# A change to a kernel

A Trainium2 kernel in raw Bass. Each change is traced through the code before it is run; then its result is given, and at the end why.

## The inputs

From the reference program:

~~~python
kernel_name = 'mk_adaln_d2_jaxref_r8_8c3f34'
~~~

The reference program's inputs, by name, type and shape:

~~~text
L0_attn_x: float32 [1, 2048, 128]
L0_attn_Wq: float32 [128, 128]
L0_attn_bq: float32 [128]
L0_attn_Wk: float32 [128, 128]
L0_attn_bk: float32 [128]
L0_attn_Wv: float32 [128, 128]
L0_attn_bv: float32 [128]
L0_ffn_cn_w1: float32 [128, 128]
L0_ffn_cn_b1: float32 [128]
L0_ffn_cn_w2: float32 [128, 64]
L0_ffn_cn_b2: float32 [64]
L0_ffn_cn_w3: float32 [64, 32]
L0_ffn_cn_b3: float32 [32]
L0_ffn_cn_w4: float32 [32, 1]
L0_ffn_cn_b4: float32 [1]
L0_ffn_gc_w1: float32 [128, 64]
L0_ffn_gc_b1: float32 [64]
L0_ffn_gc_w2: float32 [64, 32]
L0_ffn_gc_b2: float32 [32]
L0_ffn_gc_w3: float32 [32, 1]
L0_ffn_gc_b3: float32 [1]
L0_ffn_adaptive_range: float32 [1]
L0_c: float32 [1, 128]
L0_wmod: float32 [128, 768]
L1_attn_W_qkv: float32 [128, 384]
L1_attn_b_qkv: float32 [384]
L1_attn_W_proj: float32 [128, 128]
L1_attn_b_proj: float32 [128]
L1_ffn_w_router: float32 [8, 128]
L1_ffn_w_fc: float32 [8, 64, 128]
L1_ffn_w_proj: float32 [8, 128, 64]
L1_c: float32 [1, 128]
L1_wmod: float32 [128, 768]
~~~

## The kernel

This version passes the check below. Parts that the changes do not touch are left out, as marked.

~~~python
from contextlib import ExitStack
import concourse.bass as bass
from concourse import mybir
P = 128
C = 512
TPC = C // P
ALU = mybir.AluOpType
ACT = mybir.ActivationFunctionType
AX = mybir.AxisListType
F32 = mybir.dt.float32
BF16 = mybir.dt.bfloat16
LN_EPS = 1e-5
GATE_FLOOR = 0.25
MASKED = -1e30
CYCLES = 3
HEAD_DIM_L1 = 8
EXPERTS = 8
BAND_EDGES = (-2.1972245773362196, -1.0986122886681098, 1.7346010553881064, 2.9444389791664403)
BAND_STEPS = (2.0, 7.0, 2.5)
BAND_BASE = 6.0
BAND_UNIT = 0.1
def build(nc, x, Wq, bq, Wk, bk, Wv, bv, cn_w1, cn_b1, cn_w2, cn_b2, cn_w3, cn_b3, cn_w4, cn_b4,
          gc_w1, gc_b1, gc_w2, gc_b2, gc_w3, gc_b3, adaptive_range, c0, wmod0,
          W_qkv, b_qkv, W_proj, b_proj, w_router, w_fc, w_proj, c1, wmod1, out):
    _, S, D = x.shape
    T = S // P
    G = S // C
# ... lines 28 to 31 left out
    with ExitStack() as ctx:
        def sb(name, shape, dt=F32):
            return ctx.enter_context(nc.sbuf_tensor(name, shape, dt))
        def sem(name):
            return ctx.enter_context(nc.semaphore(name))
        xres = sb("xres", [P, T, D])
        ybuf = sb("ybuf", [P, 3, S])
        yT = ybuf[:, 0, :]
        yT_last = ybuf[:, 2, :]
# ... lines 41 to 44 left out
        ident = sb("ident", [P, P])
# ... lines 46 to 73 left out
        gb0_diag = sb("gb0_diag", [P, P])
# ... lines 75 to 101 left out
        cpl_a = sb("cpl_a", [P, 1])
        cpl_b = sb("cpl_b", [P, 1])
# ... lines 104 to 119 left out
        st = sb("st", [P, 4 * T, 6])
# ... lines 121 to 123 left out
        nrm = sb("nrm", [P, G, TPC, P])
# ... lines 125 to 135 left out
        mult = sb("mult", [P, S], BF16)
# ... lines 137 to 144 left out
        vT = qT
        q1T = qT
        a1 = scores[:, 0, :].rearrange("p (r u t) -> p r u t", r=2, u=2)
        th = scores[:, 1, :].rearrange("p (r u t) -> p r u t", r=2, u=2)
        cpl = band[:, 0:2, :].rearrange("p b t -> p (b t)").bitcast(F32).rearrange("p (r u t) -> p r u t", r=2, u=2)
        gain = band[:, 2:4, :].rearrange("p b t -> p (b t)").bitcast(F32).rearrange("p (r u t) -> p r u t", r=2, u=2)
# ... lines 151 to 165 left out
        sc4 = ctx.enter_context(nc.psum_tensor("sc4", [P, 4, C], F32))
        turn2 = ctx.enter_context(nc.psum_tensor("turn2", [P, 2, C], F32))
        b6 = ctx.enter_context(nc.psum_tensor("b6", [P, C], F32))
        b7 = ctx.enter_context(nc.psum_tensor("b7", [P, C], F32))
        bank = [sc4[:, i, :] for i in range(4)] + [turn2[:, i, :] for i in range(2)] + [b6[:, :], b7[:, :]]
# ... lines 171 to 195 left out
        dve_chain = sem("dve_chain")
# ... lines 197 to 199 left out
        stats_ready = sem("stats_ready")
        rstd_ready = sem("rstd_ready")
        norm_ready = sem("norm_ready")
# ... lines 203 to 218 left out
        h2_psum = [sem(f"h2_psum{r}") for r in range(2)]
        h2_ready = [sem(f"h2_ready{r}") for r in range(2)]
        h3_psum = [sem(f"h3_psum{r}") for r in range(2)]
        h3_ready = [sem(f"h3_ready{r}") for r in range(2)]
        z_psum = [sem(f"z_psum{r}") for r in range(2)]
        th_ready = [sem(f"th_ready{r}") for r in range(2)]
        y_ready = [sem(f"y_ready{r}") for r in range(2)]
        tw_psum = sem("tw_psum")
        tw_ready = sem("tw_ready")
        ctx_ready = sem("ctx_ready")
        gc_psum = sem("gc_psum")
        gc_ready = sem("gc_ready")
        gain_ready = sem("gain_ready")
        ffnT_psum = sem("ffnT_psum")
        q1_ready = sem("q1_ready")
        bn_done = sem("bn_done")
        s1_psum = sem("s1_psum")
        s1_ready = sem("s1_ready")
        signs_ready = sem("signs_ready")
        max1_ready = sem("max1_ready")
        bands_done = sem("bands_done")
        exp1_done = sem("exp1_done")
        p1T_psum = sem("p1T_psum")
        p1T_ready = sem("p1T_ready")
        attn1_psum = sem("attn1_psum")
# ... lines 244 to 256 left out
        def nchunks(i):
            return (i + TPC) // TPC
        def first_chunk(i):
            return sum(nchunks(j) for j in range(i))
        def width(i, c):
            return min(C, (i + 1) * P - c * C)
        SRING = 4
        REST = ((0, 3), (0, 4), (0, 5), (1, 0), (1, 1), (1, 3), (1, 4))
        KV_JOBS = (("k", 0, 2), ("v", 0, 3), ("q", 0, 0), ("k", 1, 1), ("v", 1, 2), ("k", 2, 3), ("k", 3, 4),
                   ("v", 2, 5), ("v", 3, 4), ("q", 1, 7), ("q", 2, 6), ("q", 3, 7))
        HALF = 2 * C
        HALVES = S // HALF
        TWIST_BANK = (6, 5, 7, 1)
        CONTEXT_BANK = 7
        FFN_OUT_BANK = (0, 1, 4, 5)
        LAST_LN_BANK = [bank[b] for b in (0, 2, 3, 7)]
        LOGIT_BANK = 1
        FC_BANK = (2, 3, 6)
        OUT_BANK = (4, 7)
        PICK_BANK = (0, 5)
        ONEHOT_PARTS = ((0, 8), (8, 12), (12, 16))
        def onehot_psum(h):
            a, b = ONEHOT_PARTS[h]
            at = (0, 2 * P, 2 * P)[h]
            return oh_ps[min(h, 1)][0:EXPERTS, at:at + (b - a) * P]
        QKV_JOBS = 4 * G
        def chunk_of(r, u):
            return 2 * (1 - r) + u
        def tiles_ahead(i):
            if i + 2 < 2 * TPC:
                return [i + 2]
            return [i + 1] if 2 * TPC <= i + 1 < T else []
        SIDE_STEPS = QKV_JOBS + G - 1 - 5
        def side_bank(j):
            return bank[4 + j] if j < 4 else bank[4]
        x_t = x.rearrange("a (t p) d -> p (a t) d", p=P)
        out_t = out.rearrange("a (t p) d -> p (a t) d", p=P)
        def col(w):
            return w.rearrange("(p a) -> p a", a=1)
# ... lines 296 to 334 left out
        FFN_LOADS = 19
        @block.gpsimd
        def _(pool):
# ... lines 338 to 354 left out
            def ln_rstd(ph, g):
                n = ph * G + g
                s = slice(n * TPC, (n + 1) * TPC)
                pool.wait_ge(stats_ready, n + 1)
                pool.tensor_scalar(veps[:, s], mv[:, s, 1], LN_EPS, None, ALU.add).then_inc(pool_chain, 1)
                pool.wait_ge(pool_chain, n + (3 if ph == 0 else 4))
                pool.tensor_tensor(rstd[:, s], veps[:, s], neghalf[:, :], ALU.pow).then_inc(rstd_ready, 1)
            for g in range(G):
# ... lines 363 to 378 left out
            for g in range(G):
                pool.wait_ge(norm_ready, g + 1)
                pool.tensor_tensor(xres[:, g * TPC:(g + 1) * TPC, :], xres[:, g * TPC:(g + 1) * TPC, :],
                                   add0_row[:, :].unsqueeze(1).to_broadcast([P, TPC, P]),
                                   ALU.add).then_inc(res_biased, 1)
            for g in range(G):
                ln_rstd(1, g)
            for g in range(G):
                ln_rstd(2, g)
            def place_query(j, u):
                pool.tensor_copy(qbuf[:, u, :], q1T[:, bass.ds(j * P, P)]).then_inc(q1_ready, 1)
            def next_query(j, u):
                pool.wait_ge(s1_psum, (j - 1) * HALVES)
                place_query(j, u)
            def last_rstd(g):
                s = slice(3 * T, 3 * T + TPC)
                pool.wait_ge(stats_ready, g + (3 * G + 1))
                pool.tensor_tensor(veps[:, s], mv[:, s, 1], epsilon[:, :], ALU.add).then_inc(pool_chain, 1)
                pool.wait_ge(pool_chain, g + (3 * G + 4))
                pool.tensor_tensor(rstd[:, s], veps[:, s], neghalf[:, :], ALU.pow).then_inc(rstd_ready, 1)
                pool.tensor_copy(xres[:, bass.ds(g * TPC, TPC), :], attended[:, :, :]).then_inc(res_biased, 1)
            pool.wait_ge(kv_ready, 3)
            place_query(0, 0)
            place_query(1, 1)
            pool.wait_ge(wvp_ready, 1)
            for g in range(G):
                pool.wait_ge(norm_ready, 2 * G + g + 1)
                pool.tensor_tensor(xres[:, g * TPC:(g + 1) * TPC, :], xres[:, g * TPC:(g + 1) * TPC, :],
                                   add1_row[:, :].unsqueeze(1).to_broadcast([P, TPC, P]),
                                   ALU.add).then_inc(res_biased, 1)
            def negate_max(j, u):
                pool.wait_ge(max1_ready, j + 1)
                pool.tensor_tensor(negmax1[:, u:u + 1], max1[:, u:u + 1], minus_unit[:, :], ALU.mult)\
                  .then_inc(bands_done, 1)
            next_query(2, 0)
            negate_max(0, 0)
            next_query(3, 1)
            negate_max(1, 1)
            pool.wait_ge(kv_ready, len(KV_JOBS))
# ... lines 418 to 433 left out
        def _(act):
# ... lines 435 to 441 left out
            act.wait_ge(ld_c, 32)
            nc.scalar.activation(tanh_c[:, :], c_col[:, :], ACT.Tanh, scale=0.5).then_inc(tanh_c_ready, 1)
            act.wait_ge(w0T_psum, 1)
            nc.scalar.activation(wqkvT0[:, 0:2, :], bank[0].rearrange("p (n e) -> p n e", n=4)[:, 0:2, :],
                                 ACT.Copy).then_inc(w0T_ready, 1)
            def affine(dst, g, src, layer, shift, scale):
                return nc.scalar.activation(dst[:, g * C:(g + 1) * C], src, ACT.Identity,
                                            bias=modc[:, layer, shift:shift + 1],
                                            scale=modp[:, layer, scale:scale + 1])
            def fetch_side(j):
# ... lines 452 to 463 left out
                else:
                    ins = nc.scalar.activation(kT[:, g * C:(g + 1) * C], src, ACT.Identity, bias=bqk0[:, 1:2])
                ins.then_inc(side_ready, 1)
            act.wait_ge(mod_ready, 1)
            for j in range(4):
                fetch_side(j)
            def exp_tile(i):
                act.wait_ge(negmax_ready, i + 1)
                if i >= 3:
                    act.wait_ge(attn_psum, i - 2)
                for c in range(nchunks(i)):
                    w = width(i, c)
                    nc.scalar.activation(probs0[i % 3][:, c * C:c * C + w],
                                         bank[(first_chunk(i) + c) % SRING][:, 0:w], ACT.Exp,
                                         bias=negmax[:, i:i + 1],
                                         accum_out=rs[:, i, c:c + 1]).then_inc(exp_done, 1)
# ... lines 480 to 492 left out
            def fetch_twisted(k):
                act.wait_ge(tw_psum, k + 1)
                nc.scalar.activation(vT[:, k * C:(k + 1) * C], bank[TWIST_BANK[k]], ACT.Copy).then_inc(tw_ready, 1)
            def gelu1(r, u, cyc):
                act.wait_ge(h1_psum[r], cyc * 2 + (u + 1))
                nc.scalar.activation(a1[:, r, u, :], bank[2 * r + u], ACT.Gelu, bias=cb1[:, :])\
                  .then_inc(h1_ready[r], 1)
            def gelu2(r, cyc):
                act.wait_ge(h2_psum[r], cyc + 1)
                nc.scalar.activation(a2[:, r, :], bank[4 + r], ACT.Gelu, bias=cb2[:, :]).then_inc(h2_ready[r], 1)
            def gelu3(r, cyc):
                act.wait_ge(h3_psum[r], cyc + 1)
                nc.scalar.activation(a3[:, r, :], bank[4 + r][0:2 * H3, :], ACT.Gelu, bias=cb3[:, :])\
                  .then_inc(h3_ready[r], 1)
            def tanh_z(r, cyc):
                for u in range(2):
                    act.wait_ge(z_psum[r], cyc * 2 + (u + 1))
                    nc.scalar.activation(th[:, r, u, :], bank[(6, 2)[r] + u], ACT.Tanh, bias=cb4h[:, :], scale=0.5)\
                  .then_inc(th_ready[r], 1)
            fetch_twisted(0)
            fetch_twisted(1)
# ... lines 514 to 530 left out
            def cycle_act(cyc):
                gelu3(1, cyc)
                gelu2(0, cyc)
                tanh_z(1, cyc)
                gelu3(0, cyc)
                tanh_z(0, cyc)
            with act.Fori(0, CYCLES - 1) as cyc:
                cycle_act(cyc)
                for r, u in ((1, 0), (1, 1), (0, 0)):
                    gelu1(r, u, cyc + 1)
                gelu2(1, cyc + 1)
                gelu1(0, 1, cyc + 1)
            cycle_act(CYCLES - 1)
            nc.scalar.activation(warm[:, :], ones[:, 0:1], ACT.Exp)
            def fetch_scores(j, u, h):
                act.wait_ge(s1_psum, j * HALVES + (h + 1))
                nc.scalar.activation(scores[:, u, h * HALF:(h + 1) * HALF], sc4[:, 2 * h:2 * h + 2, :]
                                     .rearrange("p b t -> p (b t)"), ACT.Copy).then_inc(s1_ready, 1)
            def sign_part(u, edge, a, b):
                return nc.scalar.activation(sign[:, u, edge, a:b], scores[:, u, a:b], ACT.Sign,
                                            bias=edge_bias[:, edge:edge + 1], scale=SCALE1)
            def first_norm_affine(g):
                act.wait_ge(lnT_psum, g + 1)
                affine(hT, g, bank[6 + g % 2], 1, 0, 1).then_inc(lnT_ready, 1)
            def fetch_kv(n):
                what, g, b = KV_JOBS[n]
                act.wait_ge(kv_psum, n + 1)
                if what == "v":
                    ins = nc.scalar.activation(v[:, g * TPC:(g + 1) * TPC, :],
                                               bank[b].rearrange("p (t e) -> p t e", t=TPC), ACT.Copy)
                else:
                    ins = nc.scalar.activation((q1T if what == "q" else kT)[:, g * C:(g + 1) * C], bank[b],
                                               ACT.Identity, bias=bqkv1[:, "qk".index(what):"qk".index(what) + 1])
                ins.then_inc(kv_ready, 1)
            first_norm_affine(0)
            for n in range(3):
                fetch_kv(n)
            first_norm_affine(1)
            fetch_kv(3)
            fetch_kv(4)
            first_norm_affine(2)
            first_norm_affine(3)
            fetch_scores(0, 0, 0)
            fetch_kv(5)
            fetch_kv(6)
            fetch_scores(0, 0, 1)
            for n in range(7, 11):
                fetch_kv(n)
            def exponentiate(j, u):
                act.wait_ge(bands_done, j + 1)
                nc.scalar.activation(probs[:, u, :], probs[:, u, :], ACT.Exp, bias=negmax1[:, u:u + 1],
                                     scale=BAND_UNIT * SCALE1, accum_out=rsum1[:, u:u + 1]).then_inc(exp1_done, 1)
            def attend_act(j, u, scores_too=True, meanwhile=((), ()), exp=True):
                if exp:
                    exponentiate(j, u)
# ... lines 586 to 598 left out
                if scores_too:
                    ins.then_inc(signs_ready, 1)
            for h in range(HALVES):
                fetch_scores(1, 1, h)
# ... lines 603 to 612 left out
            def last_affine(g):
                act.wait_ge(lnT_psum, G + g + 1)
                affine(hT, g, LAST_LN_BANK[g], 1, 3, 4).then_inc(lnT_ready, 1)
            def relu(n):
                act.wait_ge(fc_psum, n + 1)
                nc.scalar.activation(relu_h[n % 3], bank[FC_BANK[n % 3]], ACT.Relu).then_inc(relu_ready, 1)
            def fetch_onehot(h):
                a, b = ONEHOT_PARTS[h]
                act.wait_ge(ohT_psum, h + 1)
                nc.scalar.activation(ohT[:, a * P:b * P], onehot_psum(h), ACT.Copy).then_inc(ohT_ready, 1)
            attend_act(T - 4, 0)
            attend_act(T - 3, 1)
# ... lines 625 to 630 left out
            def square(n):
                act.wait_ge(picked_ready, n + 1)
                if n >= 2 * TPC:
                    act.wait_ge(moe_psum, n - 2 * TPC + 1)
                nc.scalar.activation(act2[:, n // TPC % 2, n % TPC, :], picked[n % 3], ACT.Square, scale=0.5)\
                  .then_inc(act_ready, 1)
# ... lines 637 to 647 left out
        def _(dve):
            links = [0]
            def link(ins):
                links[0] += 1
                ins.then_inc(dve_chain, 1)
                dve.wait_ge(dve_chain, links[0])
            def nrm_free(n):
                if n < G:
                    dve.wait_ge(side_psum, 4 * n + 1)
                elif n < 2 * G:
                    dve.wait_ge(side_psum, QKV_JOBS + n - G + 1)
                else:
                    dve.wait_ge(lnT_psum, n - 2 * G + 1)
            def ln_stats(n, g):
                for t in range(TPC):
                    last = nc.vector.bn_stats(st[:, n * TPC + t, :], xres[:, g * TPC + t, :])
                link(last)
                for t in range(TPC):
                    last = nc.vector.bn_aggr(mv[:, n * TPC + t, :], st[:, n * TPC + t, :])
                last.then_inc(stats_ready, 1)
            def ln_norm(n, g):
                dve.wait_ge(rstd_ready, n + 1)
                if n >= G:
                    nrm_free(n - G)
                for t in range(TPC):
                    k = n * TPC + t
                    last = nc.vector.tensor_scalar(nrm[:, n % G, t, :], xres[:, g * TPC + t, :],
                                                   mv[:, k, 0:1], rstd[:, k:k + 1], ALU.subtract, ALU.mult)
                last.then_inc(norm_ready, 1)
            dve.wait_ge(ld_x[0], 16)
            ln_stats(0, 0)
            ln_norm(0, 0)
            dve.wait_ge(tanh_c_ready, 1)
            dve.wait_ge(ident_ready, 1)
            link(nc.vector.scalar_tensor_tensor(out=silu_col[:, :], in0=tanh_c[:, :], scalar=1.0,
                                                in1=c_col[:, :], op0=ALU.add, op1=ALU.mult))
            for n in range(2):
                last = nc.vector.tensor_scalar(silu_b[:, n, :], ones[:, :], silu_col[:, n:n + 1], 0.5,
                                               ALU.mult, ALU.mult)
            last.then_inc(silu_ready, 1)
            def gate(out, sgn, mag, src, done=None):
                link(nc.vector.tensor_scalar(sgn, src, 0.0, 2.0, ALU.is_ge, ALU.mult))
                link(nc.vector.scalar_tensor_tensor(out=mag, in0=sgn, scalar=-1.0, in1=src,
                                                    op0=ALU.add, op1=ALU.mult))
                link(nc.vector.tensor_scalar(mag, mag, GATE_FLOOR, None, ALU.max))
                last = nc.vector.scalar_tensor_tensor(out=out, in0=sgn, scalar=-1.0, in1=mag,
                                                      op0=ALU.add, op1=ALU.mult)
                if done is None:
                    link(last)
                else:
                    last.then_inc(done, 1)
# ... lines 699 to 701 left out
            nc.vector.tensor_copy(modc[:, 0, 0:2], bank[1][:, 0:2])
            nc.vector.tensor_scalar(modp[:, 0, 0:2], bank[1][:, 0:2], 1.0, None, ALU.add).then_inc(mod_ready, 1)
            dve.wait_ge(w0T_ready, 1)
            link(nc.vector.tensor_copy(wvT0_raw[:, :], bank[0][:, 2 * P:3 * P]))
# ... lines 706 to 715 left out
            def other_modulation():
                dve.wait_ge(mod_fetched, 1)
                for dst, one in ((modc, 0.0), (modp, 1.0)):
                    nc.vector.tensor_scalar(dst[:, 0, 3:6], mod_raw[:, 0, 0:3], one, None, ALU.add)
                    nc.vector.tensor_scalar(dst[:, 1, 0:2], mod_raw[:, 0, 3:5], one, None, ALU.add)
                    nc.vector.tensor_scalar(dst[:, 1, 3:5], mod_raw[:, 0, 5:7], one, None, ALU.add)
                gate(gb0_col[:, :], gcol_sign[:, :], gcol_mag[:, :], mod_raw[:, 0, 2:3])
                nc.vector.tensor_scalar(gb0_diag[:, :], ident[:, :], gb0_col[:, :], None, ALU.mult)
                gate(gate_row[:, 1:3, :], gate_sign[:, 1:3, :], gate_mag[:, 1:3, :],
                     mod_raw[:, 1:3, :], mod_ready)
            def net_weights():
                dve.wait_ge(ld_ffn0, 16 * FFN_LOADS)
                nc.vector.tensor_scalar(w4b[:, :], ones[0:2 * H3, :], w4s[:, :], None, ALU.mult)
                nc.vector.tensor_scalar(g3b[:, :], ones[0:H3, :], g3s[:, :], None, ALU.mult)
                nc.vector.tensor_scalar(cb4h[:, :], cb4[:, :], 0.5, None, ALU.mult)
                nc.vector.tensor_scalar(gb3h[:, :], gb3s[:, :], 0.5, None, ALU.mult)
                nc.vector.tensor_scalar(cpl_b[:, :], arange[:, :], 0.3, None, ALU.mult)
                dve.wait_ge(ld_l1, 96)
                nc.vector.tensor_scalar(bv1_b[:, :], ones[:, :], bqkv1[:, 2:3], None, ALU.mult)\
                  .then_inc(ffn_w_ready, 1)
            def later_weights():
                nc.vector.tensor_copy(wfcT[:, :, :], bank[0].rearrange("p (c e) -> p c e", c=TPC))
                nc.vector.tensor_tensor(wpr[:, :, :], bank[1].rearrange("p (c e) -> p c e", c=TPC),
                                        gate_row[:, 2, :].unsqueeze(1).to_broadcast([P, TPC, P]), ALU.mult)\
                  .then_inc(wmoe_ready, 1)
            def row_max(i):
                n = nchunks(i)
                for c in range(n):
                    q = first_chunk(i) + c
                    dve.wait_ge(score_psum, q + 1)
                    last = nc.vector.tensor_reduce((negmax[:, i:i + 1] if n == 1 else mx[:, i, c:c + 1]),
                                                   bank[q % SRING][:, 0:width(i, c)], AX.X, ALU.max, negate=(n == 1))
                if n > 1:
                    link(last)
                    last = nc.vector.tensor_reduce(negmax[:, i:i + 1], mx[:, i, 0:n], AX.X, ALU.max, negate=True)
                last.then_inc(negmax_ready, 1)
            def fetch_pT(i, c):
                q = first_chunk(i) + c
                n = width(i, c) // P
                dve.wait_ge(pT_psum, q + 1)
                nc.vector.tensor_copy(pT[:, q % 2, 0:n, :],
                                      bank[5 + q % 2][:, 0:n * P].rearrange("p (t q) -> p t q", t=n))\
                  .then_inc(pT_ready, 1)
            def context_part(k):
                dve.wait_ge(side_ready, QKV_JOBS + k + 1)
                nc.vector.reduce_sum(ctx_parts[:, k:k + 1], yT[:, k * C:(k + 1) * C], AX.X)\
                  .then_inc(y_ready[1 - k // 2], 1)
            row_max(0)
            row_max(1)
            for i in range(T):
# ... lines 766 to 793 left out
                nc.vector.scalar_tensor_tensor(out=xres[:, i, :], in0=bank[7][:, 0:P], scalar=rinv[:, i:i + 1],
                                               in1=xres[:, i, :], op0=ALU.mult, op1=ALU.add).then_inc(attn_added, 1)
                if i % TPC == TPC - 1:
                    dve.wait_ge(attn_added, i + 1)
# ... lines 798 to 803 left out
            link(nc.vector.reduce_sum(ctx_sum[:, :], ctx_parts[:, :], AX.X))
            nc.vector.tensor_scalar(ctx_mean[:, :], ctx_sum[:, :], 1.0 / S, None, ALU.mult).then_inc(ctx_ready, 1)
            dve.wait_ge(wvp_psum, 1)
            nc.vector.tensor_tensor(wvp1[:, :], bank[4][:, 0:P], gate_row[:, 1, :], ALU.mult)
# ... lines 808 to 815 left out
            dve.wait_ge(tw_ready, G)
            def coupling(r, u, cyc):
                dve.wait_ge(th_ready[r], cyc * 2 + (u + 1))
                nc.vector.tensor_scalar(cpl[:, r, u, :], th[:, r, u, :], cpl_b[:, :], cpl_a[:, :],
                                        ALU.mult, ALU.add).then_inc(dve_chain, 1)
            def state(i, k):
                return ybuf[:, bass.ds(i, 1), k * C:(k + 1) * C].rearrange("p a t -> p (a t)")
            def couple(r, cyc, at):
                for u in range(2):
                    k = chunk_of(r, u)
                    coupling(r, u, cyc)
                    dve.wait_ge(dve_chain, at + (2 * u + 1))
                    nc.vector.tensor_tensor(gain[:, r, u, :], cpl[:, r, u, :], vT[:, k * C:(k + 1) * C], ALU.mult)\
                      .then_inc(dve_chain, 1)
                    dve.wait_ge(dve_chain, at + (2 * u + 2))
                    nc.vector.tensor_tensor(state(cyc + 1, k), state(cyc, k), gain[:, r, u, :], ALU.add)\
                      .then_inc(y_ready[r], 1)
            def lose(r, cyc, at):
                for u in range(2):
                    ins = nc.vector.tensor_tensor(loss[:, r, u, :], cpl[:, r, u, :], state(cyc, chunk_of(r, u)),
                                                  ALU.mult)
                ins.then_inc(dve_chain, 1)
                dve.wait_ge(dve_chain, at)
                for u in range(2):
                    k = chunk_of(r, u)
                    vs = vT[:, k * C:(k + 1) * C]
                    ins = nc.vector.tensor_tensor(vs, vs, loss[:, r, u, :], ALU.subtract)
                ins.then_inc(dve_chain, 1)
            with dve.Fori(0, CYCLES - 1) as cyc:
                couple(1, cyc, cyc * 12 + base)
                couple(0, cyc, cyc * 12 + (base + 4))
                lose(1, cyc, cyc * 12 + (base + 9))
                lose(0, cyc, cyc * 12 + (base + 11))
            links[0] = base + 12 * (CYCLES - 1)
            def last_gain(g):
                r, u = 1 - g // 2, g % 2
                coupling(r, u, CYCLES - 1)
                links[0] += 1
                dve.wait_ge(dve_chain, links[0])
                ins = nc.vector.tensor_tensor(gain[:, r, u, :], cpl[:, r, u, :], vT[:, g * C:(g + 1) * C], ALU.mult)
                if g < 2:
                    link(ins)
                    ys = yT_last[:, g * C:(g + 1) * C]
                    ins = nc.vector.tensor_tensor(ys, ys, gain[:, r, u, :], ALU.add)
                ins.then_inc(gain_ready, 1)
            def add_ffn(g):
                dve.wait_ge(ffnT_psum, g + 1)
                xs = xres[:, g * TPC:(g + 1) * TPC, :]
                link(nc.vector.tensor_tensor(xs, xs, bank[FFN_OUT_BANK[g]].rearrange("p (t e) -> p t e", t=TPC),
                                             ALU.add))
                ln_stats(2 * G + g, g)
            last_gain(0)
            last_gain(1)
            add_ffn(0)
            for g in range(1, G):
                if g + 1 < G:
                    last_gain(g + 1)
                add_ffn(g)
                ln_norm(2 * G + g - 1, g - 1)
            ln_norm(3 * G - 1, G - 1)
            BLINKS = 4
            def lower_bands(u, a, b):
                for k in range(2):
                    last = nc.vector.tensor_scalar(band[:, k, a:b], scores[:, u, a:b], BAND_EDGES[k] / SCALE1,
                                                   BAND_STEPS[k], ALU.is_ge, ALU.mult)
                return last
            def upper_steps(u, a, b):
                for k in range(2):
                    nc.vector.tensor_scalar(sign[:, u, k, a:b], scores[:, u, a:b], BAND_EDGES[2 + k] / SCALE1,
                                            2 * BAND_STEPS[2], ALU.is_ge, ALU.mult)
            def bands(j, slot, at, i=None, t=None, g=None):
                u = slot % 2
                s = scores[:, u, :]
                first = type(j) is int and j == 0
                if first:
                    for h in range(HALVES):
                        dve.wait_ge(s1_ready, h + 1)
                        upper_steps(u, h * HALF, (h + 1) * HALF)
                        last = lower_bands(u, h * HALF, (h + 1) * HALF)
                    last.then_inc(dve_chain, 1)
                else:
                    dve.wait_ge(s1_ready, j * HALVES + HALVES)
                    lower_bands(u, 0, S).then_inc(dve_chain, 1)
                if t == 0:
                    dve.wait_ge(res_biased, g + 2 * G)
                    dve.wait_ge(norm_ready, g + 3 * G)
                if i is not None:
                    add_attention(i, t)
                dve.wait_ge(dve_chain, at + 1)
                nc.vector.tensor_tensor(band_sum[:, 0, :], band[:, 0, :], band[:, 1, :], ALU.add)
                if i is not None:
                    dve.wait_ge(attn1_added, i + 1)
                    nc.vector.bn_stats(st[:, 3 * T + t, :], attended[:, t, :]).then_inc(bn_done, 1)
                if not first:
                    dve.wait_ge(signs_ready, j)
                nc.vector.tensor_tensor(band[:, 2, :], sign[:, u, 0, :], sign[:, u, 1, :], ALU.add)\
                  .then_inc(dve_chain, 1)
                dve.wait_ge(dve_chain, at + 2)
                if i is not None:
                    dve.wait_ge(bn_done, i + 1)
                step, start = (1.0, BAND_BASE - 2 * BAND_STEPS[2]) if first else (BAND_STEPS[2], BAND_BASE)
                nc.vector.tensor_scalar(band_sum[:, 1, :], band[:, 2, :], step, start,
                                        ALU.mult, ALU.add).then_inc(dve_chain, 1)
                if i is not None:
                    last = nc.vector.bn_aggr(mv[:, 3 * T + t, :], st[:, 3 * T + t, :])
                    if t == TPC - 1:
                        last.then_inc(stats_ready, 1)
                dve.wait_ge(dve_chain, at + 3)
                nc.vector.tensor_tensor(mult[:, :], band_sum[:, 0, :], band_sum[:, 1, :], ALU.add)\
                  .then_inc(dve_chain, 1)
                dve.wait_ge(dve_chain, at + 4)
                if not first:
                    dve.wait_ge(exp1_done, j)
# ... lines 929 to 933 left out
            def add_attention(i, t):
                dve.wait_ge(attn1_psum, i + 1)
                nc.vector.scalar_tensor_tensor(out=attended[:, t, :], in0=bank[6 + t % 2][:, 0:P],
                                               scalar=rinv1[:, t:t + 1],
                                               in1=xres[:, bass.ds(i, 1), :].rearrange("p a d -> p (a d)"),
                                               op0=ALU.mult, op1=ALU.add).then_inc(attn1_added, 1)
            def last_norm(g):
                dve.wait_ge(rstd_ready, g + (3 * G + 1))
                for t in range(TPC):
                    k = 3 * T + t
                    last = nc.vector.tensor_scalar(nrm[:, bass.ds(g, 1), t, :].rearrange("p a d -> p (a d)"),
                                                   attended[:, t, :], mv[:, k, 0:1], rstd[:, k:k + 1],
                                                   ALU.subtract, ALU.mult)
                last.then_inc(norm_ready, 1)
# ... lines 948 to 960 left out
            def lrelu_double(n):
                dve.wait_ge(relu_ready, n + 1)
                link(nc.vector.tensor_tensor(lrelu2[n % 2], bank[FC_BANK[n % 3]], relu_h[n % 3], ALU.add))
# ... lines 964 to 976 left out
            def pick_rows(n):
                dve.wait_ge(mask_psum, n + 1)
                if n >= 3:
                    dve.wait_ge(act_ready, n - 2)
                nc.vector.tensor_tensor(picked[n % 3], lrelu2[n % 2], bank[PICK_BANK[n % 2]], ALU.mult)\
                  .then_inc(picked_ready, 1)
# ... lines 983 to 990 left out
            def last_stats():
                add_attention(T - 1, TPC - 1)
                dve.wait_ge(attn1_added, T)
                for t in range(1, TPC):
                    last = nc.vector.bn_stats(st[:, 3 * T + t, :], attended[:, t, :])
                last.then_inc(bn_done, 1)
                dve.wait_ge(bn_done, T - 2)
                for t in range(1, TPC):
                    last = nc.vector.bn_aggr(mv[:, 3 * T + t, :], st[:, 3 * T + t, :])
                last.then_inc(stats_ready, 1)
            def add_experts(g):
                dve.wait_ge(moe_psum, (g + 1) * TPC)
                dve.wait_ge(res_biased, 3 * G)
                xs = xres[:, g * TPC:(g + 1) * TPC, :]
                nc.vector.tensor_tensor(xs, xs, bank[OUT_BANK[g % 2]].rearrange("p (t e) -> p t e", t=TPC), ALU.add)\
                  .then_inc(out_ready, 1)
# ... lines 1007 to 1023 left out
        def _(pe):
            mm = nc.tensor.matmul
            tr = nc.tensor.transpose
            def mod_column(dst, n, j):
                return mm(dst, wmod[:, n, j * P:(j + 1) * P], silu_b[:, n, 0:1], start=True, stop=True)
            def mod_row(dst, n, j):
                return mm(dst, silu_b[:, n, :], wmod[:, n, j * P:(j + 1) * P], start=True, stop=True)
# ... lines 1031 to 1040 left out
            def ln_transpose(n, dst):
                pe.wait_ge(norm_ready, n + 1)
                for t in range(TPC):
                    last = tr(dst[:, t * P:(t + 1) * P], nrm[:, n % G, t, :], ident[:, :])
                return last
# ... lines 1046 to 1067 left out
            def mod_rest():
                pe.wait_ge(ld_wmod[1], 16)
                pe.wait_ge(ld_wmod[2], 16)
                for k, (n, j) in enumerate(REST):
                    mod_column(bank[7][:, k:k + 1], n, j)
                mod_row(bank[7][:, P:2 * P], 1, 2)
                mod_row(bank[7][:, 2 * P:3 * P], 1, 5).then_inc(mod_psum, 1)
            def score_chunks(i):
                for c in range(nchunks(i)):
                    q = first_chunk(i) + c
                    w = width(i, c)
                    if q >= SRING:
                        pe.wait_ge(exp_done, q - SRING + 1)
                    diagonal = c == nchunks(i) - 1
                    last = mm(bank[q % SRING][:, 0:w], qT[:, i * P:(i + 1) * P], kT[:, c * C:c * C + w],
                              start=True, stop=not diagonal)
                    if diagonal:
                        last = mm(bank[q % SRING][:, w - P:w], identb[:, :], causal[:, :], start=False, stop=True)
                    last.then_inc(score_psum, 1)
            def transpose_probs(i, c):
                q = first_chunk(i) + c
                pe.wait_ge(exp_done, q + 1)
                if q >= 2:
                    pe.wait_ge(pT_ready, q - 1)
                for b in range(width(i, c) // P):
                    last = tr(bank[5 + q % 2][:, b * P:(b + 1) * P],
                              probs0[i % 3][:, c * C + b * P:c * C + (b + 1) * P], ident[:, :])
                last.then_inc(pT_psum, 1)
            def weigh_values(i, c):
                q = first_chunk(i) + c
                pe.wait_ge(pT_ready, q + 1)
                if c == 0 and i == 0:
                    pe.wait_ge(mod_fetched, 1)
                if c == 0 and i >= 1:
                    pe.wait_ge(attn_added, i)
                for b in range(width(i, c) // P):
                    k = c * TPC + b
                    last = mm(bank[7][:, 0:P], pT[:, q % 2, b, :], v[:, k, :], start=(k == 0), stop=(k == i))
                if c == nchunks(i) - 1:
                    last.then_inc(attn_psum, 1)
            def later_weights():
                pe.wait_ge(ld_l1, 96)
                pe.wait_ge(ld_moe, 96)
                for c in range(TPC):
                    tr(bank[0][:, c * P:(c + 1) * P], wfc_raw[:, c, :], ident[:, :])
                    tr(bank[1][:, c * P:(c + 1) * P],
                       wpr_raw[:, 2 * c:2 * c + 2, :].rearrange("p u h -> p (u h)"), ident[:, :])
                tr(bank[2][:, 0:P], wqkv1[:, 2, :], ident[:, :])
                tr(bank[2][:, P:P + EXPERTS], wr_raw[:, :], ident[0:EXPERTS, 0:EXPERTS]).then_inc(w1T_psum, 1)
# ... lines 1117 to 1138 left out
            def layer1(r, u, cyc):
                k = chunk_of(r, u)
                pe.wait_ge(y_ready[r], cyc * 2 + (u + 1))
                mm(bank[2 * r + u], w1s[:, :],
                   ybuf[:, bass.ds(cyc, 1), k * C:(k + 1) * C].rearrange("p a t -> p (a t)"),
                   start=True, stop=True).then_inc(h1_psum[r], 1)
            def twisted(k):
                mm(bank[TWIST_BANK[k]], twist[:, :], yT[:, k * C:(k + 1) * C], start=True, stop=True)\
                  .then_inc(tw_psum, 1)
# ... lines 1148 to 1159 left out
            def layer2(r, cyc):
                for u in range(2):
                    pe.wait_ge(h1_ready[r], cyc * 2 + (u + 1))
                    last = mm(bank[4 + r][u * H2:(u + 1) * H2, :], w2s[:, :], a1[:, r, u, :], start=True, stop=True)
                last.then_inc(h2_psum[r], 1)
            def layer3(r, cyc):
                pe.wait_ge(h2_ready[r], cyc + 1)
                mm(bank[4 + r][0:2 * H3, :], w3s[:, :], a2[:, r, :], start=True, stop=True).then_inc(h3_psum[r], 1)
            def layer4(r, cyc):
                pe.wait_ge(h3_ready[r], cyc + 1)
                for u in range(2):
                    mm(bank[(6, 2)[r] + u], w4b[u * H3:(u + 1) * H3, :], a3[u * H3:(u + 1) * H3, r, :],
                       start=True, stop=True).then_inc(z_psum[r], 1)
            def context_layer(k):
                pe.wait_ge(*((ctx_ready, 1) if k == 0 else (gc_ready, k)))
                w, a, m = ((g1s, ctx_mean, H2), (g2s, g_a1, H3), (g3b, g_a2, P))[k]
                mm(bank[CONTEXT_BANK][0:m, 0:1], w[:, :], a[:, :], start=True, stop=True).then_inc(gc_psum, 1)
            pe.wait_ge(tw_ready, G - 1)
            layer2(1, 0)
# ... lines 1179 to 1182 left out
            mm(bank[4][:, 0:P], wvT1[:, :], wproj1[:, :], start=True, stop=True)
            mm(bank[4][:, P:2 * P], bv1_b[:, :], wproj1[:, :], start=True, stop=True).then_inc(wvp_psum, 1)
            context_layer(2)
            pe.wait_ge(wvp_ready, 1)
            with pe.Fori(0, CYCLES - 1) as cyc:
                layer3(1, cyc)
                layer2(0, cyc)
                layer4(1, cyc)
                layer3(0, cyc)
                layer4(0, cyc)
                for r, u in ((1, 0), (1, 1), (0, 0)):
                    layer1(r, u, cyc + 1)
                layer2(1, cyc + 1)
                layer1(0, 1, cyc + 1)
            def output(g):
                r, u = 1 - g // 2, g % 2
                pe.wait_ge(gain_ready, g + 1)
                for t in range(TPC):
                    dst = bank[FFN_OUT_BANK[g]][:, t * P:(t + 1) * P]
                    last = mm(dst, yT_last[:, g * C + t * P:g * C + (t + 1) * P], gb0_diag[:, :], start=True, stop=(g < 2))
                    if g >= 2:
                        last = mm(dst, gain[:, r, u, t * P:(t + 1) * P], gb0_diag[:, :], start=False, stop=True)
                last.then_inc(ffnT_psum, 1)
            layer3(1, CYCLES - 1)
            layer2(0, CYCLES - 1)
            layer4(1, CYCLES - 1)
            layer3(0, CYCLES - 1)
            layer4(0, CYCLES - 1)
            output(0)
            output(1)
            output(2)
            def features(dst, g, n):
                return mm(dst, wqkv1[:, n, :], hT[:, g * C:(g + 1) * C], start=True, stop=True)
            def kv_job(n):
                what, g, b = KV_JOBS[n]
                before = [m for m in range(n) if KV_JOBS[m][2] == b]
                if before:
                    pe.wait_ge(kv_ready, before[-1] + 1)
                pe.wait_ge(lnT_ready, g + 1)
                if what == "v":
                    for t in range(TPC):
                        last = mm(bank[b][:, t * P:(t + 1) * P], hT[:, g * C + t * P:g * C + (t + 1) * P],
                                  wvp1[:, :], start=True, stop=True)
                else:
                    last = features(bank[b], g, "qk".index(what))
                last.then_inc(kv_psum, 1)
            def first_norm(g):
                if g >= 2:
                    pe.wait_ge(lnT_ready, g - 1)
                ln_transpose(2 * G + g, bank[6 + g % 2]).then_inc(lnT_psum, 1)
            def early_scores(h, n):
                pe.wait_ge(kv_ready, n)
                for c in range(2 * h, 2 * h + 2):
                    last = mm(bank[c], qbuf[:, 0, :], kT[:, c * C:(c + 1) * C], start=True, stop=True)
                last.then_inc(s1_psum, 1)
            pe.wait_ge(th_ready[0], 2 * CYCLES)
            pe.wait_ge(th_ready[1], 2 * CYCLES)
            first_norm(0)
            output(3)
            for n in range(3):
                kv_job(n)
            first_norm(1)
            kv_job(3)
            kv_job(4)
            first_norm(2)
            first_norm(3)
            pe.wait_ge(q1_ready, 1)
            early_scores(0, 4)
            kv_job(5)
            kv_job(6)
            early_scores(1, 7)
            kv_job(7)
            kv_job(8)
            def score_tile(j, u):
                pe.wait_ge(q1_ready, j + 1)
                for h in range(HALVES):
                    pe.wait_ge(s1_ready, (j - 1) * HALVES + (h + 1))
                    for c in range(2 * h, 2 * h + 2):
                        last = mm(bank[c], qbuf[:, u, :], kT[:, c * C:(c + 1) * C], start=True, stop=True)
                    last.then_inc(s1_psum, 1)
            def turn(j, u, h, first=False):
                if h == 0:
                    pe.wait_ge(exp1_done, j + 1)
                if not (first and h == 0):
                    pe.wait_ge(p1T_ready, j * HALVES + h)
                for k in range(HALF // P):
                    last = tr(turn2[:, k // TPC, k % TPC * P:(k % TPC + 1) * P],
                              probs[:, u, h * HALF + k * P:h * HALF + (k + 1) * P], ident[:, :])
                last.then_inc(p1T_psum, 1)
            def weigh(j, u, h, early=False):
                if h == 0 and not early:
                    pe.wait_ge(attn1_added, j - 1)
                pe.wait_ge(p1T_ready, j * HALVES + (h + 1))
                for k in range(h * HALF // P, (h + 1) * HALF // P):
                    last = mm(bank[6 + u][:, 0:P], pT[:, k // TPC, k % TPC, :], v[:, k, :],
                              start=(k == 0), stop=(k == T - 1))
                if h == 1:
                    last.then_inc(attn1_psum, 1)
            def attend(j, u, start=False, early=False, meanwhile=None):
                turn(j, u, 0, first=start)
                if not start:
                    weigh(j - 1, 1 - u, 1)
                if meanwhile:
                    meanwhile()
                turn(j, u, 1)
                weigh(j, u, 0, early)
# ... lines 1289 to 1300 left out
            def logits(g):
                pe.wait_ge(lnT_ready, G + g + 1)
                for t in range(TPC):
                    k = g * TPC + t
                    last = mm(bank[LOGIT_BANK][:, k * EXPERTS:(k + 1) * EXPERTS], hT[:, k * P:(k + 1) * P], wrT[:, :],
                              start=True, stop=True)
                return last
            def expand(n):
                g, c = n // TPC, n % TPC
                if n >= 3:
                    pe.wait_ge(picked_ready, n - 2)
                mm(bank[FC_BANK[n % 3]], wfcT[:, c, :], hT[:, g * C:(g + 1) * C], start=True, stop=True).then_inc(fc_psum, 1)
            def pick(n):
                g, c = n // TPC, n % TPC
                if n >= 2:
                    pe.wait_ge(picked_ready, n - 1)
                mm(bank[PICK_BANK[n % 2]], expert_sel[:, c, :, :].rearrange("p u h -> p (u h)"),
                   ohT[:, g * C:(g + 1) * C], start=True, stop=True).then_inc(mask_psum, 1)
            def contract(n):
                g, c = n // TPC, n % TPC
                pe.wait_ge(act_ready, n + 1)
                if c == 0 and g >= 2:
                    pe.wait_ge(out_ready, g - 1)
                for t in range(TPC):
                    last = mm(bank[OUT_BANK[g % 2]][:, t * P:(t + 1) * P], act2[:, g % 2, c, t * P:(t + 1) * P],
                              wpr[:, c, :], start=(c == 0 and t == 0),
                              stop=(c == TPC - 1 and t == TPC - 1))
                last.then_inc(moe_psum, 1)
            def turn_onehot(h):
                a, b = ONEHOT_PARTS[h]
                pe.wait_ge(onehot_ready, 1 if h < 2 else 2)
                for t in range(a, b):
                    last = tr(onehot_psum(h)[:, (t - a) * P:(t - a + 1) * P], onehot[:, t, :], identb[:, :])
                last.then_inc(ohT_psum, 1)
            def first_logits():
                logits(0)
# ... lines 1337 to 1359 left out
            N = G * TPC
# ... lines 1361 to 1377 left out
_INS = ['L0_attn_x', 'L0_attn_Wq', 'L0_attn_bq', 'L0_attn_Wk', 'L0_attn_bk', 'L0_attn_Wv', 'L0_attn_bv',
# ... lines 1379 to 1383 left out
def kernel(**inputs):
# ... lines 1385 to 1389 left out
    for name in _INS:
        a = np.ascontiguousarray(inputs[name])
        arrays[f"in_{name}"] = a
        args.append(nc.dram_tensor(f"in_{name}", a.shape, mybir.dt.from_np(a.dtype), kind="ExternalInput").ap())
    shape = inputs['L0_attn_x'].shape
    args.append(nc.dram_tensor("out", shape, F32, kind="ExternalOutput").ap())
# ... lines 1396 to 1399 left out
~~~

## The check

Each version is built for the chip and then run in the instruction-level simulator with its race detector on. The run must end, and the outputs must be finite and agree with the reference within bounds. A version can fail by a data race, a semaphore race, a deadlock, NaN or inf, wrong values, a read of memory that it has not written, or a refusal by the build. The simulator fills memory that was never written with NaN and refuses most reads of bytes that still belong to an earlier tile. The race detector takes semaphore waits and drains, with what follows from them, as order. Queue order serves between TensorE's matmuls and transposes, except in the row-tile case below; on another engine it does not order a compute instruction's write after an earlier compute instruction's read, whatever the distance. It also counts as data races, when nothing orders them, two engines on one PSUM bank and 32-partition quadrant, reads included; two matmuls from different row tiles of one tiling mode into one bank and quadrant; and two Pool instructions in which different Q7 cores both read or both write the same 16 partitions, the cores being counted from each operand's start partition. A wait on an engine's compute instruction covers its earlier compute instructions. Most reads of SBUF or PSUM bytes last written under another tensor's name are refused, padding included.

## Change 1, to the kernel above

~~~diff
--- before.py
+++ after.py
@@ -228,6 +228,8 @@
         ctx_ready = sem("ctx_ready")
         gc_psum = sem("gc_psum")
         gc_ready = sem("gc_ready")
+        cpl_ready = sem("cpl_ready")
+        res_saved = sem("res_saved")
         gain_ready = sem("gain_ready")
         ffnT_psum = sem("ffnT_psum")
         q1_ready = sem("q1_ready")
@@ -402,7 +404,7 @@
             place_query(1, 1)
             pool.wait_ge(wvp_ready, 1)
             for g in range(G):
-                pool.wait_ge(norm_ready, 2 * G + g + 1)
+                pool.wait_ge(res_saved, g + 1)
                 pool.tensor_tensor(xres[:, g * TPC:(g + 1) * TPC, :], xres[:, g * TPC:(g + 1) * TPC, :],
                                    add1_row[:, :].unsqueeze(1).to_broadcast([P, TPC, P]),
                                    ALU.add).then_inc(res_biased, 1)
@@ -541,6 +543,15 @@
                 gelu2(1, cyc + 1)
                 gelu1(0, 1, cyc + 1)
             cycle_act(CYCLES - 1)
+            for u in range(2):
+                act.wait_ge(th_ready[0], 2 * (CYCLES - 1) + (u + 1))
+                nc.scalar.activation(th[:, 0, u, :], th[:, 0, u, :], ACT.Identity, bias=cpl_a[:, :],
+                                     scale=cpl_b[:, :]).then_inc(cpl_ready, 1)
+            def save_residual(g):
+                act.wait_ge(ffnT_psum, g + 1)
+                nc.scalar.activation(xres[:, g * TPC:(g + 1) * TPC, :],
+                                     bank[FFN_OUT_BANK[g]].rearrange("p (t e) -> p t e", t=TPC),
+                                     ACT.Copy).then_inc(res_saved, 1)
             nc.scalar.activation(warm[:, :], ones[:, 0:1], ACT.Exp)
             def fetch_scores(j, u, h):
                 act.wait_ge(s1_psum, j * HALVES + (h + 1))
@@ -562,10 +573,14 @@
                     ins = nc.scalar.activation((q1T if what == "q" else kT)[:, g * C:(g + 1) * C], bank[b],
                                                ACT.Identity, bias=bqkv1[:, "qk".index(what):"qk".index(what) + 1])
                 ins.then_inc(kv_ready, 1)
+            save_residual(0)
+            save_residual(1)
             first_norm_affine(0)
+            save_residual(2)
             for n in range(3):
                 fetch_kv(n)
             first_norm_affine(1)
+            save_residual(3)
             fetch_kv(3)
             fetch_kv(4)
             first_norm_affine(2)
@@ -658,20 +673,22 @@
                     dve.wait_ge(side_psum, QKV_JOBS + n - G + 1)
                 else:
                     dve.wait_ge(lnT_psum, n - 2 * G + 1)
-            def ln_stats(n, g):
+            def ln_stats(n, g, src=None):
                 for t in range(TPC):
-                    last = nc.vector.bn_stats(st[:, n * TPC + t, :], xres[:, g * TPC + t, :])
+                    last = nc.vector.bn_stats(st[:, n * TPC + t, :],
+                                              xres[:, g * TPC + t, :] if src is None else src[:, t, :])
                 link(last)
                 for t in range(TPC):
                     last = nc.vector.bn_aggr(mv[:, n * TPC + t, :], st[:, n * TPC + t, :])
                 last.then_inc(stats_ready, 1)
-            def ln_norm(n, g):
+            def ln_norm(n, g, src=None):
                 dve.wait_ge(rstd_ready, n + 1)
                 if n >= G:
                     nrm_free(n - G)
                 for t in range(TPC):
                     k = n * TPC + t
-                    last = nc.vector.tensor_scalar(nrm[:, n % G, t, :], xres[:, g * TPC + t, :],
+                    last = nc.vector.tensor_scalar(nrm[:, n % G, t, :],
+                                                   xres[:, g * TPC + t, :] if src is None else src[:, t, :],
                                                    mv[:, k, 0:1], rstd[:, k:k + 1], ALU.subtract, ALU.mult)
                 last.then_inc(norm_ready, 1)
             dve.wait_ge(ld_x[0], 16)
@@ -849,30 +866,28 @@
             links[0] = base + 12 * (CYCLES - 1)
             def last_gain(g):
                 r, u = 1 - g // 2, g % 2
-                coupling(r, u, CYCLES - 1)
-                links[0] += 1
-                dve.wait_ge(dve_chain, links[0])
-                ins = nc.vector.tensor_tensor(gain[:, r, u, :], cpl[:, r, u, :], vT[:, g * C:(g + 1) * C], ALU.mult)
                 if g < 2:
-                    link(ins)
-                    ys = yT_last[:, g * C:(g + 1) * C]
-                    ins = nc.vector.tensor_tensor(ys, ys, gain[:, r, u, :], ALU.add)
-                ins.then_inc(gain_ready, 1)
-            def add_ffn(g):
+                    coupling(r, u, CYCLES - 1)
+                    links[0] += 1
+                    dve.wait_ge(dve_chain, links[0])
+                else:
+                    dve.wait_ge(cpl_ready, g - 1)
+                nc.vector.tensor_tensor(gain[:, r, u, :], (cpl if g < 2 else th)[:, r, u, :],
+                                        vT[:, g * C:(g + 1) * C], ALU.mult).then_inc(gain_ready, 1)
+            def residual(g):
+                return bank[FFN_OUT_BANK[g]].rearrange("p (t e) -> p t e", t=TPC)
+            def residual_stats(g):
                 dve.wait_ge(ffnT_psum, g + 1)
-                xs = xres[:, g * TPC:(g + 1) * TPC, :]
-                link(nc.vector.tensor_tensor(xs, xs, bank[FFN_OUT_BANK[g]].rearrange("p (t e) -> p t e", t=TPC),
-                                             ALU.add))
-                ln_stats(2 * G + g, g)
+                ln_stats(2 * G + g, g, residual(g))
             last_gain(0)
             last_gain(1)
-            add_ffn(0)
+            residual_stats(0)
             for g in range(1, G):
                 if g + 1 < G:
                     last_gain(g + 1)
-                add_ffn(g)
-                ln_norm(2 * G + g - 1, g - 1)
-            ln_norm(3 * G - 1, G - 1)
+                residual_stats(g)
+                ln_norm(2 * G + g - 1, g - 1, residual(g - 1))
+            ln_norm(3 * G - 1, G - 1, residual(G - 1))
             BLINKS = 4
             def lower_bands(u, a, b):
                 for k in range(2):
@@ -1194,23 +1209,30 @@
                     layer1(r, u, cyc + 1)
                 layer2(1, cyc + 1)
                 layer1(0, 1, cyc + 1)
-            def output(g):
+            def output_state(g):
+                for t in range(TPC):
+                    dst = bank[FFN_OUT_BANK[g]][:, t * P:(t + 1) * P]
+                    mm(dst, ident[:, :], xres[:, g * TPC + t, :], start=(t == 0), stop=False)
+                    mm(dst, yT_last[:, g * C + t * P:g * C + (t + 1) * P], gb0_diag[:, :], start=False, stop=False)
+            def output_gain(g):
                 r, u = 1 - g // 2, g % 2
                 pe.wait_ge(gain_ready, g + 1)
                 for t in range(TPC):
-                    dst = bank[FFN_OUT_BANK[g]][:, t * P:(t + 1) * P]
-                    last = mm(dst, yT_last[:, g * C + t * P:g * C + (t + 1) * P], gb0_diag[:, :], start=True, stop=(g < 2))
-                    if g >= 2:
-                        last = mm(dst, gain[:, r, u, t * P:(t + 1) * P], gb0_diag[:, :], start=False, stop=True)
+                    last = mm(bank[FFN_OUT_BANK[g]][:, t * P:(t + 1) * P], gain[:, r, u, t * P:(t + 1) * P],
+                              gb0_diag[:, :], start=False, stop=(t == TPC - 1))
                 last.then_inc(ffnT_psum, 1)
             layer3(1, CYCLES - 1)
             layer2(0, CYCLES - 1)
             layer4(1, CYCLES - 1)
             layer3(0, CYCLES - 1)
             layer4(0, CYCLES - 1)
-            output(0)
-            output(1)
-            output(2)
+            output_state(0)
+            output_gain(0)
+            output_state(1)
+            output_gain(1)
+            output_state(2)
+            output_state(3)
+            output_gain(2)
             def features(dst, g, n):
                 return mm(dst, wqkv1[:, n, :], hT[:, g * C:(g + 1) * C], start=True, stop=True)
             def kv_job(n):
@@ -1238,7 +1260,7 @@
             pe.wait_ge(th_ready[0], 2 * CYCLES)
             pe.wait_ge(th_ready[1], 2 * CYCLES)
             first_norm(0)
-            output(3)
+            output_gain(3)
             for n in range(3):
                 kv_job(n)
             first_norm(1)
~~~

### Trace

1. The hunks, in order.
- New semaphores `cpl_ready` and `res_saved`.
- Pool: the `add1_row` update of `xres` waits on `res_saved >= g+1` in place of `norm_ready >= 2G+g+1`.
- ACT: two in-place Identity activations on `th[:, 0, u, :]` with pointer `scale=cpl_b`, `bias=cpl_a`, incrementing `cpl_ready`; new `save_residual(g)` copies `bank[FFN_OUT_BANK[g]]` to `xres`, incrementing `res_saved`.
- ACT: `save_residual(0..3)` placed among `first_norm_affine` and `fetch_kv`.
- DVE: `ln_stats` and `ln_norm` take `src`.
- DVE: `last_gain` loses the add into `yT_last`, uses `th` for g >= 2; `add_ffn` is replaced by `residual_stats`, which reads the PSUM bank; `ln_norm` of phase 2 also reads the bank.
- PE: `output` splits into `output_state` (identity times `xres`, then `yT_last`) and `output_gain`; new order.
- PE: `output(3)` becomes `output_gain(3)`.

2. Sizes. `KV_JOBS` names groups 0 to 3, `ONEHOT_PARTS` ends at 16 and `N = G * TPC`, so G = 4, T = 16, TPC = 4. `FFN_OUT_BANK = (0, 1, 4, 5)`. Each bank view is [128, 512] fp32, all four quadrants.

3. Accumulation flags. For g = 0, `output_state` issues `mm(dst, ident, xres[:, t, :], start=(t == 0), stop=False)` for t = 0..3. Only t = 0 carries `start`. The Trainium skill, PSUM — Partial Sum Buffer, states that the first flag clears the written-bits of the whole bank on the quadrants written, and that a later matmul without it overwrites where a bit is clear and adds where it is set. So columns 128..511 are overwritten by the identity matmuls at t = 1..3, then `yT_last` and `gain` add. `ident.T @ xres` gives [token, d], the layout of the other two terms. Does another `start=True` land in an open bank? Bank 5 is open from `output_state(3)` to `output_gain(3)`; between them come `output_gain(2)` (bank 4) and `first_norm(0)` (bank 6). None touches bank 5. The sum is xres + (y + gain) · diag, which equals the old result for every g.

4. PE overwriting banks 0, 1, 4, 5 in `output_state`. `output_state(0)` has no `gain_ready` wait. Bank 0 and bank 1 were last read by `gelu1(0, 0, 2)` and `gelu1(0, 1, 2)`. PE earlier ran `layer2(0, 2)`, waiting `h1_ready[0] >= 5` and `>= 6`, which those two raise. Bank 4 was last read by `gelu3(0, 2)`; `layer4(0, 2)` waits `h3_ready[0] >= 3`. Bank 5 by `gelu3(1, 2)`; `layer4(1, 2)` waits `h3_ready[1] >= 3`. All four are covered. The reads of `yT_last` (`ybuf[:, 2, :]`) follow `layer1(r, u, 2)`, which waited `y_ready[r] >= 5, 6`; the state written by `couple` at cyc = 1 is complete, and no DVE write to it remains.

5. PE reading `xres`. Its last DVE write in the printed lines is the attention add of layer 0, which precedes `couple` on DVE, and a wait on an engine's compute instruction covers its earlier compute instructions; the `y_ready` waits of step 4 order it. ACT's write in `save_residual(g)` waits `ffnT_psum >= g+1`, raised by the last matmul of `output_gain(g)`, after the reads in `output_state(g)`. The write cannot pass the read.

6. The `th` path. `tanh_z(0, 2)` raises `th_ready[0]` to 5 and 6. The new activations wait `2 * 2 + (u + 1)` = 5, 6, so each reads a finished tanh. `cpl_ready` goes to 1, 2; `last_gain(2)` waits `g - 1` = 1 and reads `th[:, 0, 0, :]` (r = 1 - 1 = 0, u = 0); `last_gain(3)` waits 2 and reads u = 1. `vT` chunk is `chunk_of(0, u)` = 2 + u = g. Values match `coupling`. `cpl_b` is written in `net_weights`, and `cpl_a` in lines left out; ACT already sits behind `th_ready` chains that pass through DVE's `coupling` and `y_ready`. `links` counts: one increment per `coupling` for g < 2, none for g >= 2, and `link` in `ln_stats` keeps its own count. The counts agree.

7. `save_residual(0)` against `residual_stats(0)`. The lines:
- PE: `last.then_inc(ffnT_psum, 1)` in `output_gain(0)`.
- ACT: `act.wait_ge(ffnT_psum, g + 1)`, then `activation(xres[...], bank[FFN_OUT_BANK[g]]..., ACT.Copy)`.
- DVE: `dve.wait_ge(ffnT_psum, g + 1)`, then `bn_stats(..., src[:, t, :])` with `src = residual(g)`, bank 0.
Both engines read bank 0, all 128 partitions. Does anything order the two? ACT before `save_residual(0)` waits on `th_ready[0]`, its own semaphore, and on `ffnT_psum >= 1`; the `warm` Exp has no wait. PE raised `ffnT_psum` to 1 after `gain_ready >= 1`, from `last_gain(0)`, which comes before `residual_stats(0)` on DVE, so that chain puts ACT after no bank read of DVE. In the other direction, DVE before `residual_stats(0)` waits on `th_ready[1]` (5, 6), `dve_chain` and `ffnT_psum >= 1`. `th_ready[1]` comes from `tanh_z(1, 2)`, earlier than the copy on ACT. `res_saved` is waited on only by Pool. The same page of the Trainium skill states that two engines on one bank and quadrant collide, ScalarE read with VectorE read included, and the check counts that pair as a race. Neither read is ordered with the other: a data race on bank 0.

8. The same pair on the other banks. `ln_norm(8, 0, residual(0))` reads bank 0 again, after `cpl_ready >= 1`, which precedes the copy on ACT, and `rstd_ready >= 9` from Pool's `ln_rstd(2, 0)`, which precedes Pool's `res_saved` wait; unordered as well. `save_residual(1)` on bank 1 waits only `ffnT_psum >= 2`, as does `residual_stats(1)`. `save_residual(2)` on bank 4 follows `lnT_psum >= 1`, hence `ln_norm(8)`, but `residual_stats(2)` comes later on DVE with no wait on ACT. Bank 5 repeats it.

9. PE reusing the output banks. `kv_job(2)` writes bank 0 after `lnT_ready >= 1`, behind `save_residual(0)` and `ln_norm(8)`: ordered. `kv_job(3)` writes bank 1 after `lnT_ready >= 2`, behind `ln_norm(9)`. `kv_job(6)` on bank 4 waits `lnT_ready >= 4`; `kv_job(7)` on bank 5 follows it, behind `ln_norm(11)` and `save_residual(3)`. These are closed.

10. Deadlock check. `save_residual(2)` needs `output_gain(2)`, which needs `last_gain(2)`, which needs `cpl_ready >= 1`, raised earlier on ACT. `output_gain(3)` needs `last_gain(3)`, issued on DVE after `ln_norm(8)`, which `first_norm(0)` consumed just before. `save_residual(3)` waits `ffnT_psum >= 4`, raised before the `kv_job`s it follows. No cycle appears.

11. Legality. ACT and DVE may read PSUM; `tensor_scalar` has one PSUM tensor input and two fp32 pointer scalars in SBUF. The identity matmul has fp32 operands in SBUF, 128 columns. Parts of `attend_act`, `bands`, `choose`, `fetch_side`, `kernel` and `side_job` are left out and do not decide the bank 0 pair.

12. Weighing. The arithmetic and the flags hold, and no wait is unreachable. The fault met first is the unordered ScalarE copy and VectorE `bn_stats` on bank 0, both released by `ffnT_psum >= 1`; the missing order is present on every schedule, and banks 1, 4 and 5 repeat it. The forecast is a data race reported as a PSUM bank conflict.

Verdict before the run: it fails with a data race (chance of passing: 4 in 100).

### Result

The version failed with a data race.

~~~text
PsumBankConflict: PSUM bank conflict (core 0): Activation READ(sc4) and the earlier DVE READ(sc4) both use PSUM bank 0, partitions 0-31, and nothing orders them: the earlier instruction is DVE instruction #330 and engine Activation is only synchronized with DVE instructions through #324.
Prior Instruction I-1481 : DVE BNStats out=[dt.float32@st_set+210:[[384, 128], [1, 6]]] in=[dt.float32@sc4_set+384:[[2048, 128], [1, 128]]]  update:S[dve_chain]++1
Current Instruction I-559 : ACT Activation wait:S[ffnT_psum]>=1 out=[dt.float32@xres_set:[[2048, 128], [1, 512]]] in=[dt.float32@sc4_set:[[2048, 128], [1, 512]], 0, 1, 0] func=ActivationFunctionType.Copy  update:S[res_saved]++1
~~~

## Trying a fix

Step 7 found this pair: DVE #330, `bn_stats` in `residual_stats(0)`, and the ACT copy I-559 of `save_residual(0)` on bank 0, synchronized only through #324. Step 8 extends it. Each copy must follow `ln_norm(2G+g)`, DVE's last read of that bank, hence `norm_ready >= 2G+g+1`.

~~~diff
--- before.py
+++ after.py
@@ -549,5 +549,5 @@
                                      scale=cpl_b[:, :]).then_inc(cpl_ready, 1)
             def save_residual(g):
-                act.wait_ge(ffnT_psum, g + 1)
+                act.wait_ge(norm_ready, 2 * G + g + 1)
                 nc.scalar.activation(xres[:, g * TPC:(g + 1) * TPC, :],
                                      bank[FFN_OUT_BANK[g]].rearrange("p (t e) -> p t e", t=TPC),
~~~

The wait puts each copy behind both DVE reads of its bank, and behind `ffnT_psum` through `residual_stats(g)`. The new risk is a deadlock: `save_residual(1)` and `save_residual(2)` need counts 10 and 11 while `kv_job(0)` waits for ACT. `output_gain(2)` and `output_gain(3)` precede the `kv_job` calls on PE, and `ln_norm` needs no later ACT work, so no cycle closes. A hidden fault in the left-out lines or the numbers remains possible but unlikely. Chance of passing: 88 in 100.

The patched version passed the check.

The run confirms the order and that no deadlock arises; the patched version was not run on a chip. The patch cures the fault. "DVE's last read of that bank" holds only for the residual: `pick_rows` reads banks 0 and 5 later. Nor must the copy come last: a wait of DVE on `res_saved` before its reads of the bank, untested, would order the pair too. With the patch `first_norm_affine(0)` stands behind `ln_norm(9)`, which it does not need; moving `save_residual(1)` after it, untested, would lift that order.

## Why change 1 failed

Two engines may not use one bank and quadrant at once, reads included: the check states it, and so does the Trainium skill, PSUM — Partial Sum Buffer. Before the change, `add_ffn` was the bank's one reader there. A run on a chip could go wrong too, where the two reads overlap in time: that page reports error 1004 and mostly wrong data for colliding readers.

The trace in hindsight. Steps 7 and 8 decide it and hold. Step 6 rested on left-out lines for the writer of `cpl_a`, and step 5 on the printed writes of `xres` alone; the patched version keeps those new accesses and passes, which settles both for the simulator. It also keeps `start=(t == 0)`, in line with step 3. The further conflicts of step 8 were not reported by the failing run; the one patched wait orders them too.

To carry over. When a change gives a PSUM bank and quadrant a second engine, be it only a reader, check that each access of one engine is ordered with those of the other, by a wait that covers the earlier access, directly or through other engines; a shared wait on the matmul's semaphore releases both readers together and orders nothing between them.
